# A change to a kernel

A Trainium2 kernel in raw Bass. Each change is traced through the code before it is run; then its result is given, and at the end why.

## The inputs

The reference program's inputs, by name, type and shape:

~~~text
x: float32 [8, 256, 512]
ctx_2048: float32 [8, 256, 512]
L0_attn_Wq: float32 [16, 512, 32]
L0_attn_bq: float32 [16, 32]
L0_attn_Wk: float32 [16, 512, 32]
L0_attn_bk: float32 [16, 32]
L0_attn_Wv: float32 [16, 512, 32]
L0_attn_bv: float32 [16, 32]
L0_attn_Wo: float32 [512, 512]
L0_attn_bo: float32 [512]
L0_xattn_ssm_kernel: float32 [32, 512]
L0_xattn_D: float32 [32]
L0_ffn_router_weight: float32 [8, 512]
L0_ffn_gate_up_proj: float32 [8, 704, 512]
L0_ffn_down_proj: float32 [8, 512, 352]
L0_ffn_sh_gate_w: float32 [1408, 512]
L0_ffn_sh_up_w: float32 [1408, 512]
L0_ffn_sh_down_w: float32 [512, 1408]
L0_ffn_shared_gate_w: float32 [1, 512]
L1_attn_Wq: float32 [512, 512]
L1_attn_bq: float32 [512]
L1_attn_Wk: float32 [512, 128]
L1_attn_bk: float32 [128]
L1_attn_Wv: float32 [512, 128]
L1_attn_bv: float32 [128]
L1_attn_Wo: float32 [512, 512]
L1_attn_bo: float32 [512]
L1_xattn_Wq: float32 [512, 512]
L1_xattn_bq: float32 [512]
L1_xattn_Wk: float32 [512, 512]
L1_xattn_bk: float32 [512]
L1_xattn_Wv: float32 [512, 512]
L1_xattn_bv: float32 [512]
L1_xattn_Wo: float32 [512, 512]
L1_xattn_bo: float32 [512]
L1_ffn_w_gate: float32 [2048, 512]
L1_ffn_w_up: float32 [2048, 512]
L1_ffn_w_down: float32 [512, 2048]
~~~

## The kernel

This version passes the check below. Parts that the changes do not touch are left out, as marked.

~~~python
from contextlib import ExitStack
import numpy as np
import concourse.bass as bass
from concourse import mybir
from concourse.alu_op_type import AluOpType as ALU
F32 = mybir.dt.float32
F32R = mybir.dt.float32r
BF16 = mybir.dt.bfloat16
I32 = mybir.dt.int32
F8 = mybir.dt.float8e4
ACT = mybir.ActivationFunctionType
AX_X = mybir.AxisListType.X
P = 128
B, T, D = 8, 256, 512
NT = T // P
KC = D // P
# ... lines 17 to 21 left out
FI = 2048
# ... lines 23 to 27 left out
class Steps:
    def __init__(self, eng, sem, it, per_iteration):
        self.eng, self.sem, self.it, self.n, self.k = eng, sem, it, per_iteration, 0
# ... lines 31 to 34 left out
    def after(self, k=None):
        self.eng.wait_ge(self.sem, self.it * self.n + (self.k if k is None else k))
    def end(self):
        assert self.k == self.n, (self.k, self.n)
class Room:
    def __init__(self, nc, ctx, tag):
        self.nc, self.ctx, self.tag, self.sems = nc, ctx, tag, []
        ctx.callback(self.leave)
    def leave(self):
        if self.sems:
            self.nc.clear_and_free_semaphores(self.sems)
            self.nc.all_engine_barrier()
    def sb(self, name, shape, dt):
        return self.ctx.enter_context(self.nc.sbuf_tensor(f"{self.tag}_{name}", shape, dt))
    def ps(self, name, shape, dt):
        return self.ctx.enter_context(self.nc.psum_tensor(f"{self.tag}_{name}", shape, dt))
    def sem(self, name):
        self.sems.append(self.nc.alloc_semaphore(name=f"{self.tag}_{name}"))
        return self.sems[-1]
# ... lines 54 to 80 left out
def wait(eng, sem, count):
    if not isinstance(count, int) or count > 0:
        eng.wait_ge(sem, count)
def attention(nc, c, tag, kind, x_in, x_out, w, zero_x=None, zero_y=None):
# ... lines 85 to 90 left out
    with ExitStack() as ctx:
        room = Room(nc, ctx, tag)
        sb, sem = room.sb, room.sem
# ... lines 94 to 96 left out
        stage = sb("stage", [P, 2, KC, D], F32)
# ... lines 98 to 145 left out
        w_in = [sem(f"w_in{n}") for n in range(len(names))]
        w_hi, w_lo = sem("w_hi"), sem("w_lo")
# ... lines 148 to 172 left out
        if gqa:
# ... lines 174 to 177 left out
            FIRST = [("X", 0), ("X", 1), ("Q", 0), ("Q", 1), ("KV", 0), ("KV", 1), ("TQ", 0), ("TK", 0), ("N", 0), ("N", 1)]
        else:
# ... lines 180 to 183 left out
            FIRST = [("X", 0), ("X", 1), ("V", 0), ("V", 1), ("QK", 0), ("QK", 1), ("QK", 2), ("QK", 3), ("N", 0), ("N", 1)]
        STEADY = [j for step in JOBS for slot in step for j in slot]
# ... lines 186 to 188 left out
        class Round:
# ... lines 190 to 213 left out
            def count(self, job):
                return self.base + self.jobs.index(job) + 1
            def wait_done(self, eng, n):
                n = max(n, 0)
                by_act = copied_of(self.jobs[:n])
                wait(eng, job_done, self.done_base + n - by_act)
                if gqa:
                    wait(eng, job_copied, self.copied + by_act)
# ... lines 222 to 224 left out
            def done_before(self, job):
                if isinstance(self.b, int) and self.b <= 1:
                    before = FIRST if self.b == 0 else Round(0, has_prev=False).jobs
                elif not self.has_next:
                    before = Round(2, has_x=False).jobs
                else:
                    before = STEADY
# ... lines 232 to 258 left out
        def wait_emptied(eng, what, n, a, b, back=0, only_last=False):
# ... lines 260 to 265 left out
            if last or not only_last:
                wait(eng, act_emptied, b * ACT_RING + by_act)
            if not last or not only_last:
                wait(eng, dve_emptied, b * (RING - ACT_RING) + i - by_act)
# ... lines 270 to 281 left out
        def _(sp):
            def load(b):
                sp.dma_start(x_sb[:, :, :], batch_of(x_rows, b)).then_inc(x_loaded, 16)
                if cross:
                    wait(sp, c_lo, b)
                    sp.dma_start(c_sb[:, :, :], w["ct"][bass.ds(b, 1)].rearrange("o (k p) t -> p (o k) t", p=P)).then_inc(c_loaded, 16)
            def run(r):
                if not r.units and r.has_next:
                    load(0)
                    for n, name in enumerate(names):
                        if n >= 2:
                            sp.wait_ge(w_lo, n - 1)
                        sp.dma_start(stage[:, n % 2, :, 0:width[name]],
                                     w[name].rearrange("(k p) n -> p k n", p=P)).then_inc(w_in[n], 16)
# ... lines 296 to 308 left out
                if r.has_x:
                    sp.wait_ge(job_full, r.base if r.units else r.count(("X", 1)))
                    load(r.b + 2)
                if r.units:
                    wait(sp, xr_used, r.b)
# ... lines 314 to 328 left out
        def _(pool):
# ... lines 330 to 333 left out
            def run(r):
# ... lines 335 to 356 left out
                def take_values():
# ... lines 358 to 360 left out
                    wait(pool, v_last_ready, b)
# ... lines 362 to 421 left out
        def _(pe):
            def run(r):
# ... lines 424 to 445 left out
                def weights(name):
                    if not r.units:
                        pe.wait_ge(w_lo, names.index(name) + 1)
                def do(job):
# ... lines 450 to 459 left out
                    if what in ("X", "N"):
                        if i == 0:
                            pe.wait_ge(x_loaded, (r.count_x(job) - 1) // NT * 16 + 16 if not r.units else b * 16 + 48)
# ... lines 463 to 494 left out
                def scores(g):
# ... lines 496 to 501 left out
                    for pairs in ([[0], [1]] if gqa else [[0, 1]]):
                        wait(pe, exp_ready, (b * NG + g) * 2 - 1 + pairs[-1])
# ... lines 504 to 524 left out
                def values(g, b):
# ... lines 526 to 531 left out
                    for s in range(NT):
                        first = next(tt for tt in range(NT) if s * P < keys[tt])
# ... lines 534 to 541 left out
                if not r.units:
# ... lines 543 to 549 left out
                    if r.has_next:
                        pe.wait_ge(w_lo, len(names))
# ... lines 552 to 563 left out
        def _(act):
            def run(r):
                b = r.b
                def split_context(b):
                    act.wait_ge(c_loaded, b * 16 + 16)
                    if r.units:
                        act.wait_ge(job_full, r.count(("QK", 3)))
                    elif b:
                        act.wait_ge(job_full, r.count(("QK", 3)))
                    nc.scalar.activation(cT[0][:, :, :], c_sb[:, :, :], ACT.Copy).then_inc(c_hi, 1)
                def split_x(job):
                    i = job[1]
                    ps, _ = r.bank(job)
                    act.wait_ge(job_full, r.count(job))
                    nc.scalar.activation(xT[0][:, :, i * P:(i + 1) * P],
                                         ps.rearrange("p (k t) -> p k t", t=P), ACT.Copy).then_inc(job_hi, 1)
# ... lines 580 to 588 left out
                def copy_turned(g, p, b):
# ... lines 590 to 592 left out
                    nc.scalar.activation(pT_sb[:, g % 2, h, 0:PT_COLS], ring_ps[:, bank, 0:PT_COLS],
                                         ACT.Copy).then_inc(act_emptied, 1)
                def copy_rotated(job):
                    ps, _ = r.bank(job)
                    act.wait_ge(job_full, r.count(job))
                    nc.scalar.activation((qT if job[0] == "TQ" else kT)[:, :, :], ps.bitcast(BF16).rearrange("p (k t) -> p k t", t=T),
                                         ACT.Copy).then_inc(job_copied, 1)
                def scale_rows():
                    act.wait_ge(shift_ready, b)
                    wait(act, y_stored, 16 * b - 16)
# ... lines 603 to 606 left out
                if not r.units:
# ... lines 608 to 611 left out
                    if r.has_next:
                        if cross:
                            split_context(0)
                        for n, name in enumerate(names):
                            act.wait_ge(w_in[n], 16)
                            nc.scalar.activation(W[name][0][:, :, :], stage[:, n % 2, :, 0:width[name]],
                                                 ACT.Copy).then_inc(w_hi, 1)
# ... lines 619 to 646 left out
        def _(dve):
            def run(r):
                b = r.b
                def empty(job):
# ... lines 651 to 654 left out
                    dve.wait_ge(job_full, r.count(job))
# ... lines 656 to 663 left out
                    elif what == "V":
                        wait(dve, v_ready, 2 * b + 2)
# ... lines 666 to 668 left out
                    elif what == "KV":
                        wait(dve, v_ready, 2 * b + 2)
                        for dst, n in ((k_sb, slice(0, KV)), (v_new, slice(KV, 2 * KV))):
                            last = nc.vector.tensor_tensor(dst[:, i, :], ps[:, n], bkv_row[:, n], ALU.add)
                    elif what == "Y":
                        if i == 0:
                            dve.wait_ge(xr_ready, b * NT)
                            wait(dve, y_ready, b - 1)
# ... lines 677 to 748 left out
                if not r.units:
# ... lines 750 to 754 left out
                    if r.has_next:
                        for n, name in enumerate(names):
                            dve.wait_ge(w_hi, n + 1)
                            nc.vector.tensor_tensor(W[name][1][:, :, :], stage[:, n % 2, :, 0:width[name]],
                                                    W[name][0][:, :, :].bitcast(F32), ALU.subtract).then_inc(w_lo, 1)
# ... lines 760 to 809 left out
def convolution(nc, c, tag, x_in, x_out, kernels, gains, keys, strips, route):
    with ExitStack() as outer:
        room = Room(nc, outer, tag)
        sb, sem = room.sb, room.sem
# ... lines 814 to 818 left out
        with ExitStack() as ctx:
# ... lines 820 to 838 left out
            t_ps = [y_ps[:, u, 0, :].rearrange("p (k t) -> p k t", t=P) for u in range(2)]
# ... lines 840 to 901 left out
            def _(act):
                rows = [bass.AP(strips[a].tensor, strips[a].offset, [[PAD + D, CH], [1, P], [1, D]]) for a in range(2)]
                def head(h, u):
# ... lines 905 to 907 left out
                    nc.scalar.activation(kk_hl[0][:, u], kk[:, u], ACT.Copy).then_inc(hi, 1)
                act.wait_ge(gained, 1)
                nc.scalar.activation(taps_hl[0][:, :], taps[:, :], ACT.Copy).then_inc(taps_hi, 1)
# ... lines 911 to 914 left out
                nc.scalar.activation(qT[:, :, :, CW:CX, :], qT[:, :, :, 0:CX - CW, :], ACT.Copy).then_inc(wrapped, 1)
# ... lines 916 to 991 left out
        with ExitStack() as ctx:
            room = Room(nc, ctx, tag + "c")
            sb, ps, sem = room.sb, room.ps, room.sem
            assert N == TILES
            R = 4
# ... lines 997 to 1003 left out
            router = sb("router", [P, KC, E + 1], F32)
            centred = sb("centred", [P, KC, E + 1], F32)
            logits = sb("logits", [P, TILES, E + 1], F32)
# ... lines 1007 to 1009 left out
            iota = sb("iota", [P, E], F32)
            before = sb("before", [P, P], BF16)
            ones = sb("ones", [P, P], BF16)
            taken = sb("taken", [P, TILES, E], BF16)
            gap = sb("gap", [P, 2, TILES], F32)
            rank = sb("rank", [P, TILES, E], F32)
            row = sb("row", [P, 2, TILES, E], F32)
            rowf = sb("rowf", [P, 2, TILES], F32)
            count_i = sb("count_i", [P, E], I32)
            units = sb("units", [P, E], F32)
            first = sb("first", [P, E], F32)
            r_ps = ps("r_ps", [P, R, D], F32)
            l_ps = ps("l_ps", [P, TILES, E + 1], F32)
# ... lines 1023 to 1042 left out
            def _(pool):
                def add(n):
                    if n >= R:
                        pool.wait_ge(scored, n - R + 1)
                    half = slice(n % NT * (CH // NT), (n % NT + 1) * (CH // NT))
# ... lines 1048 to 1054 left out
                nc.gpsimd.memset(before[:, :], 1.0).then_inc(consts, 1)
                nc.gpsimd.iota(iota[:, :], pattern=[[1, E]], base=0, channel_multiplier=0,
                               allow_small_or_imprecise_dtypes=True).then_inc(consts, 1)
                pool.wait_ge(consts, 4)
                nc.gpsimd.affine_select(out=before[:, :], in_=before[:, :], compare_op=ALU.is_gt, fill=0.0, base=0,
# ... lines 1060 to 1070 left out
            def _(pe):
                pe.wait_ge(router_in, 16)
                pe.wait_ge(consts, 1)
                for k in range(KC):
                    last = nc.tensor.matmul(m_ps[:, 0:E + 1], mean_of[:, :], router[:, k, :], start=k == 0, stop=k == KC - 1)
# ... lines 1076 to 1096 left out
                for n in range(TILES):
                    last = nc.tensor.matmul(n_ps[:, 0:E], ones[:, :], taken[:, n, :], start=n == 0, stop=n == TILES - 1)
                last.then_inc(ranked, 1)
                for d in range(TILES - 1, 0, -1):
                    nc.tensor.matmul(rank_ps[:, d * E:TILES * E], ones[:, :], flat[:, 0:(TILES - d) * E],
                                     start=d == TILES - 1, stop=False, skip_group_check=True)
                nc.tensor.matmul(rank_ps[:, 0:TILES * E], before[:, :], flat, start=False, stop=True,
                                 skip_group_check=True).then_inc(ranked, 1)
            @block.vector
            def _(dve):
                dve.wait_ge(averaged, 1)
                average = m_ps[:, 0:E + 1].rearrange("p (o e) -> p o e", o=1).to_broadcast([P, KC, E + 1])
# ... lines 1109 to 1136 left out
                def step(ins):
                    st.done(ins)
                    st.after()
# ... lines 1140 to 1142 left out
                step(nc.vector.tensor_tensor(logits[:, :, :], l_ps[:, :, :],
                                             rstd[:, :].rearrange("p (n o) -> p n o", o=1).to_broadcast([P, TILES, E + 1]), ALU.mult))
                for n in range(TILES):
                    last = nc.vector.max(top[:, n, :], logits[:, n, 0:E])
                step(last)
                for n in range(TILES):
                    last = nc.vector.max_index(index[:, n, :], top[:, n, :], logits[:, n, 0:E])
                step(last)
                wide = [P, TILES, E]
# ... lines 1152 to 1162 left out
                nc.vector.tensor_copy(gap[:, 1, :], logits[:, :, E]).then_inc(gapped, 1)
                dve.wait_ge(ranked, 1)
                step(nc.vector.tensor_scalar(count_i[:, :], n_ps[:, 0:E], float(ROWS - 1), None, ALU.add))
                step(nc.vector.tensor_scalar(count_i[:, :], count_i[:, :], 8, None, ALU.arith_shift_right))
                step(nc.vector.tensor_scalar(units[:, :], count_i[:, :], 1.0, None, ALU.max))
                step(nc.vector.memset(first[:, 0:1], 0.0))
                for e in range(1, E):
                    step(nc.vector.tensor_tensor(first[:, e:e + 1], first[:, e - 1:e], units[:, e - 1:e], ALU.add))
                nc.vector.tensor_copy(route.table[:, 0:E], units[:, :])
                nc.vector.tensor_copy(route.table[:, E:2 * E], first[:, :])
# ... lines 1173 to 1176 left out
                begin = first[:, :].rearrange("p (o e) -> p o e", o=1).to_broadcast(wide)
                dve.wait_ge(ranked, 2)
                step(nc.vector.scalar_tensor_tensor(rank[:, :, :], begin, float(ROWS),
                                                    rank_ps[:, 0:TILES * E].rearrange("p (n e) -> p n e", e=E), ALU.mult, ALU.add))
# ... lines 1181 to 1192 left out
E = 8
ROWS = 256
UT = ROWS // P
EC = 3
SC = 11
TOKENS = B * T
UNITS = 2 * TOKENS // ROWS + E - 1
SORTED = (UNITS + 1 + TOKENS // ROWS) * ROWS
TILES = TOKENS // P
class Route:
    def __init__(self, room, router):
        self.router = router
        self.hot = [room.sb(f"hot{a}", [P, TILES, E], F32) for a in range(2)]
# ... lines 1206 to 1208 left out
        self.table = room.sb("table", [P, 2 * E], I32)
class Mlp:
    def __init__(self, nc, room, c, chunks):
        self.nc, self.c, self.F = nc, c, chunks
        sb, ps, sem = room.sb, room.ps, room.sem
        self.x_sb = sb("x_sb", [P, UT, D], F32)
        self.xT = (sb("xT_hi", [P, KC, ROWS], F32R), sb("xT_lo", [P, KC, ROWS], F32R))
        self.g_sb = sb("g_sb", [P, 3, ROWS], F32)
        self.h_sb = sb("h_sb", [P, 3, ROWS], F32)
        self.h = (sb("h_hi", [P, 3, ROWS], F32R), sb("h_lo", [P, 3, ROWS], F32R))
        self.gu_ps = ps("gu_ps", [P, 3, 2, ROWS], F32)
        self.t_ps = ps("t_ps", [P, KC, ROWS], F32)
# ... lines 1221 to 1224 left out
        self.multiplied, self.h_lo, self.h_used = sem("multiplied"), sem("h_lo"), sem("h_used")
        self.h_hi = sem("h_hi")
        self.o_used = sem("o_used")
    def ring_free(self, eng, sem, s, f):
        last = f - 3 if f >= 3 else max(x for x in range(self.F) if x % 3 == f) - self.F
        eng.wait_ge(sem, s * self.F + last + 1 + 3)
    def turn(self, pe, s):
        pe.wait_ge(self.x_in, s * 16 + 16)
        pe.wait_ge(self.xT_lo, s + 1)
        for t in range(UT):
            for k in range(KC):
                last = self.nc.tensor.transpose(self.t_ps[:, k, t * P:(t + 1) * P], self.x_sb[:, t, k * P:(k + 1) * P],
# ... lines 1237 to 1248 left out
    def down(self, pe, s, f, w):
# ... lines 1250 to 1256 left out
        last.then_inc(self.h_used, 1)
    def output_full(self, dve, s):
        dve.wait_ge(self.h_used, s * self.F + self.F + 3)
    def split_x_hi(self, act, s):
        act.wait_ge(self.turned, s + 1)
        self.nc.scalar.activation(self.xT[0][:, :, :], self.t_ps[:, :, :], ACT.Copy).then_inc(self.xT_hi, 1)
    def silu(self, act, s, f):
        act.wait_ge(self.gu_full, s * self.F + f + 1)
        self.ring_free(act, self.multiplied, s, f)
        self.nc.scalar.activation(self.g_sb[:, f % 3, :], self.gu_ps[:, f % 3, 0, :], ACT.Silu).then_inc(self.gated, 1)
    def split_h_hi(self, act, s, f):
        act.wait_ge(self.multiplied, s * self.F + f + 4)
        self.ring_free(act, self.h_used, s, f)
        self.nc.scalar.activation(self.h[0][:, f % 3, :], self.h_sb[:, f % 3, :], ACT.Copy).then_inc(self.h_hi, 1)
    def split_x_lo(self, dve, s):
        dve.wait_ge(self.xT_hi, s + 1)
        self.nc.vector.tensor_tensor(self.xT[1][:, :, :], self.t_ps[:, :, :], self.xT[0][:, :, :].bitcast(F32),
# ... lines 1274 to 1283 left out
class MxWeights:
    def __init__(self, nc, room, weights, out, per):
        sb, sem = room.sb, room.sem
        self.nc, self.weights, self.out, self.PER = nc, weights, out, per
        assert per % 2 == 0
# ... lines 1289 to 1293 left out
        self.w_in = [sem(f"mx_w_in{u}") for u in range(2)]
# ... lines 1295 to 1298 left out
    def _load(self, sp, n, u):
        sp.dma_start(self.w_sb[:, u, :], self.weights[bass.ds(n, 1)].rearrange("o p i -> (o p) i")).then_inc(self.w_in[u], 16)
# ... lines 1301 to 1322 left out
    def scale(self, dve, s, j):
        v, u = self.nc.vector, j % 2
        w, power = self.w_sb[:, u, :].rearrange("p (b e) -> p b e", e=MXB), self.block_scale[:, u, :]
        dve.wait_ge(self.w_in[u], (s * (self.PER // 2) + j // 2) * 16 + 16)
# ... lines 1327 to 1348 left out
        pool.wait_ge(self.w_out[u], (s * (self.PER // 2) + j // 2) * 16 + 16)
        g.tensor_tensor(self.w16[:, u, :].rearrange("p (b e) -> p b e", e=MXB), w.rearrange("p (b e) -> p b e", e=MXB),
                        self._wide(self.block_scale[:, u, :]), ALU.mult).then_inc(self.quantised, 1)
# ... lines 1352 to 1364 stand in the diff
        row_sb = sb("row_sb", [P, 2, D], F32)
        place_now = [sb(f"place_now{a}", [P, 2], I32) for a in range(2)]
        w_in = [sem(f"w_in{u}") for u in range(2)]
        w_hi, w_lo = sem("w_hi"), sem("w_lo")
# ... lines 1369 to 1372 left out
        quant = MxWeights(nc, room, mx_weights, mx_quantised, NW // (TOKENS // ROWS))
# ... lines 1374 to 1376 left out
        NU = TOKENS // ROWS
        @block.sync
        def _(sp):
            def load(s):
                sp.wait_ge(m.turned, s)
                sp.dma_start(m.x_sb[:, :, :], xu[bass.ds(s, 1)].rearrange("o p t d -> (o p) t d")).then_inc(m.x_in, 16)
# ... lines 1383 to 1386 left out
            def unit(s, with_weights):
                j = 0
                if with_weights:
                    for f in range(SC):
                        sp.wait_ge(w_lo, f + 1)
                        sp.dma_start(stage[:, f % 2, :], w["shared"][:, f, :]).then_inc(w_in[f % 2], 16)
                        if f == 0:
                            quant.begin_transfers(sp)
                        if f >= 4 and f % 2 == 0 and j < quant.PER:
# ... lines 1396 to 1401 stand in the diff
                sp.dma_start(yu[bass.ds(s, 1)].rearrange("o p t d -> (o p) t d"), o_sb[:, :, :]).then_inc(stored, 16)
                load_residual(s + 1)
            sp.sem_inc(stored, 16)
            sp.dma_start(xr_sb[:, :, :], xu[0]).then_inc(xr_in, 16)
            unit(0, True)
            with sp.Fori(1, NU - 1) as s:
                unit(s, False)
            sp.wait_ge(m.turned, NU)
            sp.dma_start(m.x_sb[:, :, :], xu[0]).then_inc(m.x_in, 16)
            for j in range(quant.PER):
                quant.transfers(sp, NU - 1, j, more=j < quant.PER - 2)
            quant.end_transfers(sp, NU)
# ... lines 1414 to 1419 stand in the diff
                n = i * 2 + u
                if not fresh:
                    pool.wait_ge(sent[u], i * 32)
# ... lines 1423 to 1433 left out
            def steps(i, fresh):
                assert NU == TILES // 2
# ... lines 1436 to 1440 left out
            with pool.Fori(1, NU) as i:
                steps(i, False)
            for u in range(2):
# ... lines 1444 to 1449 stand in the diff
                    pe.wait_ge(w_lo, f + 3)
                    m.up(pe, s, f, wu)
                    if f >= 2:
                        m.down(pe, s, f - 2, wd)
                m.turn(pe, s + 1)
                m.down(pe, s, SC - 2, wd)
                m.down(pe, s, SC - 1, wd)
        @block.scalar
        def _(act):
            def split_weights(f):
                act.wait_ge(w_in[f % 2], f // 2 * 16 + 16)
                nc.scalar.activation(wu[0][:, f].rearrange("p k n -> p (k n)"), stage[:, f % 2, 0:KC * 2 * P], ACT.Copy)
                nc.scalar.activation(wd[0][:, f, :], stage[:, f % 2, KC * 2 * P:], ACT.Copy).then_inc(w_hi, 1)
            def unit(s, with_weights):
                for f in range(SC):
                    if with_weights and f + 2 < SC:
                        split_weights(f + 2)
                    m.silu(act, s, f)
                    if f >= 1:
                        m.split_h_hi(act, s, f - 1)
                m.split_h_hi(act, s, SC - 1)
                m.split_x_hi(act, s + 1)
# ... lines 1472 to 1474 left out
            unit(0, True)
            with act.Fori(1, NU) as s:
                unit(s, False)
        @block.vector
        def _(dve):
            dve.sem_inc(w_lo, 2)
            dve.sem_inc(m.xT_lo, 1)
            dve.sem_inc(m.multiplied, 3)
            dve.sem_inc(m.h_used, 3)
            dve.sem_inc(m.h_lo, 3)
            dve.sem_inc(m.o_used, 1)
            def split_weights(f):
                dve.wait_ge(w_hi, f + 1)
                nc.vector.tensor_tensor(wu[1][:, f].rearrange("p k n -> p (k n)"), stage[:, f % 2, 0:KC * 2 * P],
                                        wu[0][:, f].rearrange("p k n -> p (k n)").bitcast(F32), ALU.subtract)
                nc.vector.tensor_tensor(wd[1][:, f, :], stage[:, f % 2, KC * 2 * P:], wd[0][:, f, :].bitcast(F32),
                                        ALU.subtract).then_inc(w_lo, 1)
            pieces = [(n // 2, n % 2) for n in range(2 * quant.PER)]
            ahead = len(pieces) - (SC - 1)
# ... lines 1494 to 1496 left out
            def unit(s, with_weights):
                quantise(s, pieces[:ahead])
                for f in range(SC):
                    if with_weights and f + 2 < SC:
                        split_weights(f + 2)
                    m.multiply(dve, s, f)
                    if f >= 1:
                        m.split_h_lo(dve, s, f - 1)
                    quantise(s, pieces[ahead + f:ahead + f + 1])
                m.split_h_lo(dve, s, SC - 1)
                m.split_x_lo(dve, s + 1)
                m.output_full(dve, s)
                dve.wait_ge(stored, s * 16 + 16)
                dve.wait_ge(xr_in, s * 16 + 16)
                for t in range(UT):
                    gate = shared_gate[:, bass.ds(s * UT + t, 1)]
                    nc.vector.scalar_tensor_tensor(o_sb[:, t, :], m.o_ps[:, t, :], gate, xr_sb[:, t, :],
                                                   ALU.mult, ALU.add).then_inc(gated_out, 1)
                dve.wait_ge(gated_out, s * UT + UT)
                dve.sem_inc(m.o_used, 1)
# ... lines 1517 to 1520 left out
            unit(0, True)
            with dve.Fori(1, NU) as s:
                unit(s, False)
    with ExitStack() as ctx:
# ... lines 1525 to 1539 stand in the diff
        copied, stored = sem("copied"), sem("stored")
        apart = sem("apart")
# ... lines 1542 to 1559 stand in the diff
                sp.wait_ge(m.turned, s)
                sp.dma_start(m.x_sb[:, :, :], xu[bass.ds(s, 1)].rearrange("o p t d -> (o p) t d")).then_inc(m.x_in, 16)
            sp.dma_start(m.x_sb[:, :, :], xu[0]).then_inc(m.x_in, 16)
            sp.sem_inc(stored, 16)
            def unit(s, u):
# ... lines 1565 to 1571 stand in the diff
            sp.sem_inc(apart, 1)
        @block.gpsimd
        def _(pool):
            pool.sem_inc(w_used, 2)
            def load(e, n):
                pool.sem_inc(apart, 1)
                pool.dma_start(wraw[:, piece[n]],
# ... lines 1579 to 1585 stand in the diff
                    nc.gpsimd.tensor_copy(whl[u][0][:, piece[n]], wraw[:, piece[n]]).then_inc(w_hi, 1)
                    pool.wait_ge(w_hi, e * PIECES + n + 1)
                    nc.gpsimd.tensor_tensor(whl[u][1][:, piece[n]], wraw[:, piece[n]],
                                            whl[u][0][:, piece[n]].bitcast(F32), ALU.subtract).then_inc(w_split, 1)
# ... lines 1590 to 1598 stand in the diff
            with pool.Fori(1, E // 2 - 1) as i:
                split(i * 2, 0)
                split(i * 2 + 1, 1)
            split(E - 2, 0)
            split(E - 1, 1, last=True)
        @block.tensor
        def _(pe):
            m.turn(pe, 0)
            def unit(s, u):
                for f in range(EC):
                    m.up(pe, s, f, wu[u])
# ... lines 1610 to 1624 stand in the diff
                m.silu(act, s, 0)
                m.silu(act, s, 1)
                m.split_h_hi(act, s, 0)
                m.silu(act, s, 2)
# ... lines 1629 to 1635 stand in the diff
            dve.sem_inc(m.multiplied, 3)
            dve.sem_inc(m.h_used, 3)
            dve.sem_inc(m.h_lo, 3)
# ... lines 1639 to 1645 stand in the diff
            def unit(s, u):
                m.multiply(dve, s, 0)
                m.multiply(dve, s, 1)
                m.split_h_lo(dve, s, 0)
                m.multiply(dve, s, 2)
                m.split_h_lo(dve, s, 1)
                m.split_h_lo(dve, s, 2)
                m.split_x_lo(dve, s + 1)
                m.output_full(dve, s)
                dve.wait_ge(stored, s * 16 + 16)
# ... lines 1656 to 1662 stand in the diff
        N = TILES
        x_sb = sb("x_sb", [P, N, D], F32)
        e_sb = [sb(f"e{a}_sb", [P, N, D], F32) for a in range(2)]
        stats = sb("stats", [P, N, 6], F32)
# ... lines 1667 to 1672 left out
        first, second, stat, mean_ready = sem("first"), sem("second"), sem("stat"), sem("mean_ready")
# ... lines 1674 to 1687 left out
        def _(pool):
            def gather(n):
                for a in range(2):
                    nc.gpsimd.indirect_dma_start(
                        out=e_sb[a][:, n, :], out_offset=None, in_=sorted_y[0:UNITS * ROWS, :],
                        in_offset=bass.IndirectOffsetOnAxis(ap=place[a][:, n:n + 1], axis=0)).then_inc(gathered[n], 16)
            def root(m):
                pool.wait_ge(var_ready, m + 1)
                two = slice(2 * m, 2 * m + 2)
# ... lines 1697 to 1711 left out
        def _(dve):
# ... lines 1713 to 1718 left out
            def variance(m):
                two = slice(2 * m, 2 * m + 2)
                dve.wait_ge(mean_ready, 2 * m + 2)
                nc.vector.tensor_scalar(veps[:, two], mv[:, two, 1], LN_EPS, None, ALU.add).then_inc(var_ready, 1)
            def shifts(m):
                two = slice(2 * m, 2 * m + 2)
# ... lines 1725 to 1727 left out
            for n in range(N + 8):
                if n < N:
                    dve.wait_ge(x_loaded[n // 2], 16)
                    dve.wait_ge(gathered[n], 32)
                    add(0, n, x_sb[:, n, :], first)
                if 1 <= n <= N:
                    mean(n - 1)
                if n < N:
                    dve.wait_ge(first, n + 1)
# ... lines 1737 to 1744 left out
def moe_layout(a):
    def pairs(gate, up, chunks):
        both = np.zeros((2, chunks * P, D), np.float32)
# ... lines 1748 to 1753 left out
    shared = np.concatenate([pairs(a["L0_ffn_sh_gate_w"], a["L0_ffn_sh_up_w"], SC), downs(a["L0_ffn_sh_down_w"], SC)], 2)
    inner = a["L0_ffn_down_proj"].shape[2]
    gu, dn = a["L0_ffn_gate_up_proj"], a["L0_ffn_down_proj"]
    experts = np.stack([np.concatenate([pairs(gu[e, :inner], gu[e, inner:], EC).reshape(P, -1),
                                        downs(dn[e], EC).reshape(P, -1)], 1) for e in range(E)])
    router = np.concatenate([a["L0_ffn_router_weight"], a["L0_ffn_shared_gate_w"]])
    router = router.reshape(E + 1, KC, P).transpose(2, 1, 0).reshape(P, -1)
    return {"shared": shared, "experts": experts, "router": router}
def mx_ffn(nc, c, tag, x_in, x_out, weights):
    WB = 4
    NJ = FI // 512
    N = B * NT
    with ExitStack() as outer:
        wT = Room(nc, outer, tag).sb("wT", [P, NW, KC, P], BF16)
        with ExitStack() as ctx:
            room = Room(nc, ctx, tag + "w")
            sb, sem = room.sb, room.sem
            R = 4
            w16 = sb("w16", [P, R, WB, D], BF16)
            t_ps = room.ps("t_ps", [P, 2, WB, KC * P], BF16)
            w_in = [sem(f"w_in{u}") for u in range(R)]
# ... lines 1775 to 1780 left out
            assert STEPS % R == 0
            @block.sync
            def _(sp):
                def load(n, u):
                    sp.dma_start(w16[:, u], w_tiles[bass.ds(n, 1)].rearrange("o p t i -> (o p) t i")).then_inc(w_in[u], 16)
                for u in range(R):
                    load(u, u)
                with sp.Fori(1, STEPS // R) as i:
                    for u in range(R):
                        sp.wait_ge(turned, i * R + u - R + 1)
                        sp.sem_inc(apart, 1)
                        load(i * R + u, u)
            @block.tensor
            def _(pe):
                pe.sem_inc(copied[0], 1)
                pe.sem_inc(copied[1], 1)
                with pe.Fori(0, STEPS // R) as i:
                    for u in range(R):
                        pe.wait_ge(w_in[u], i * 16 + 16)
                        pe.wait_ge(copied[u % 2], i * (R // 2) + u // 2 + 1)
                        for t in range(WB):
                            for k in range(KC):
                                last = nc.tensor.transpose(t_ps[:, u % 2, t, k * P:(k + 1) * P],
                                                           w16[:, u, t, k * P:(k + 1) * P], c.ident16[:, :])
                        last.then_inc(turned, 1)
            def into_wT(n, u):
                return (wT[:, bass.ds(n * WB, WB)].rearrange("p t k o -> p (t k o)"), t_ps[:, u].rearrange("p t i -> p (t i)"))
            @block.scalar
            def _(act):
                with act.Fori(0, STEPS // 2) as i:
                    act.wait_ge(turned, i * 2 + 1)
                    act.sem_inc(apart, 1)
                    nc.scalar.activation(*into_wT(i * 2, 0), ACT.Copy).then_inc(copied[0], 1)
            @block.vector
            def _(dve):
                with dve.Fori(0, STEPS // 2) as i:
                    dve.wait_ge(turned, i * 2 + 2)
                    nc.vector.tensor_scalar(*into_wT(i * 2 + 1, 1), 1.0, None, ALU.mult).then_inc(copied[1], 1)
        with ExitStack() as ctx:
            room = Room(nc, ctx, tag + "f")
# ... lines 1821 to 1826 left out
            NQ = NJ // 2
            inner = sb("inner", [P, 2, 1024], F32)
            iq = sb("iq", [P, NJ, 512], BF16)
# ... lines 1830 to 1840 left out
            y_sb = sb("y_sb", [P, D], F32)
            stats = sb("stats", [P, 6], F32)
            mv = sb("mv", [P, 2], F32)
            veps = sb("veps", [P, 1], F32)
# ... lines 1845 to 1851 stand in the diff
            x_quant, x_turned, x_copied = sem("x_quant"), sem("x_turned"), sem("x_copied")
            gu_full, gated, inner_ready = sem("gu_full"), sem("gated"), sem("inner_ready")
            i_quant, i_turned, i_copied = sem("i_quant"), sem("i_turned"), sem("i_copied")
            down_step, summed = sem("down_step"), sem("summed")
# ... lines 1856 to 1865 left out
            def _(sp):
                def load(i, u):
                    n = i * 2 + u
                    sp.wait_ge(x_quant, n + 1)
                    sp.dma_start(x_sb[:, u, :], x_rows[bass.ds(n, 1)].rearrange("o p d -> (o p) d")).then_inc(x_in_sem[u], 16)
# ... lines 1871 to 1877 left out
                def steps(i, stores=(True, True), loads=True):
                    for u in range(2):
                        if loads:
                            load(i + 1, u)
# ... lines 1882 to 1885 left out
                load(0, 0)
                load(0, 1)
                steps(0, stores=(False, False))
                steps(1, stores=(False, True))
                with sp.Fori(2, N // 2 - 1) as i:
# ... lines 1891 to 1896 left out
            def _(pool):
# ... lines 1898 to 1901 left out
                def steps(n, u, twice_before=True, twice_after=True):
# ... lines 1903 to 1906 left out
                    if twice_before:
# ... lines 1908 to 1913 left out
                steps(0, 0, twice_before=False)
                steps(1, 1, twice_before=False)
                with pool.Fori(1, N // 2 - 1) as i:
# ... lines 1917 to 1921 left out
                root(N - 1)
            @block.tensor
            def _(pe):
# ... lines 1925 to 1931 stand in the diff
                def gate_up(n, u, j):
                    s = n * NJ + j
                    if j == 0:
# ... lines 1935 to 1942 left out
                def turn_i(n, j):
                    s = n * NJ + j
                    pe.wait_ge(i_quant, n * NQ + j // 2 + 1)
                    pe.wait_ge(i_copied, s + 1)
                    for k in range(KC):
                        last = nc.tensor.transpose(t_ps[:, j % 2, k * P:(k + 1) * P], iq[:, j, k * P:(k + 1) * P], c.ident16[:, :])
                    last.then_inc(i_turned, 1)
                def down(n, u, j):
                    s = n * NJ + j
                    pe.wait_ge(i_copied, s + 3)
                    if j == 0:
                        pe.wait_ge(summed, n + 1)
                    for k in range(KC):
                        w = wT[:, 32:48, k, :].rearrange("p (r q) o -> p r q o", q=NJ)[:, :, j, :]
                        last = nc.tensor.matmul(d_ps[:, u, :].rearrange("p (r o) -> p r o", o=P), iqT[:, j % 2, k, :], w,
                                                start=j == 0 and k == 0, stop=j == NJ - 1 and k == KC - 1)
# ... lines 1959 to 1972 stand in the diff
                steps(1, 1, True, False)
                with pe.Fori(1, N // 2 - 1) as i:
                    steps(i * 2, 0, True, True)
                    steps(i * 2 + 1, 1, True, True)
                steps(N - 2, 0, True, True)
                steps(N - 1, 1, True, True, after=False)
                turn_i(N - 2, NJ - 1)
                down(N - 2, 0, NJ - 1)
                turn_i(N - 1, 0)
                for j in range(NJ):
                    if j < NJ - 1:
                        turn_i(N - 1, j + 1)
                    down(N - 1, 1, j)
            @block.scalar
            def _(act):
                act.sem_inc(x_copied, 1)
                act.sem_inc(i_copied, 2)
                act.sem_inc(down_step, 2)
                def copy_x(n, u):
                    act.wait_ge(x_turned, n + 1)
                    nc.scalar.activation(xqT[:, u].rearrange("p k t -> p (k t)"), x_ps, ACT.Copy).then_inc(x_copied, 1)
                def silu(n, j):
                    s = n * NJ + j
                    act.wait_ge(gu_full, s + 1)
                    act.wait_ge(inner_ready, s + 1)
                    nc.scalar.activation(g_sb[:, j % 2, :], gu_ps[:, j % 2, 0, :], ACT.Silu).then_inc(gated, 1)
                def copy_i(n, j):
                    s = n * NJ + j
                    act.wait_ge(i_turned, s + 1)
                    act.wait_ge(down_step, s + 1)
# ... lines 2003 to 2015 stand in the diff
                with act.Fori(1, N // 2 - 1) as i:
                    steps(i * 2, 0, True, True)
                    steps(i * 2 + 1, 1, True, True)
                steps(N - 2, 0, True, True)
                steps(N - 1, 1, True, True, after=False)
                copy_i(N - 2, NJ - 1)
                for j in range(NJ):
                    copy_i(N - 1, j)
            @block.vector
            def _(dve):
# ... lines 2026 to 2052 left out
                def rescale_pair(n, q):
                    wait(dve, i_copied, n * NJ + 2 * q)
# ... lines 2055 to 2058 left out
                def rescale_x(n):
                    wait(dve, x_turned, n)
                    dve.sem_inc(idle, 1)
                    rescale(x_place, n, xq[:, :], x_quant)
                def add_residual(n, i, u):
                    dve.wait_ge(res_in[u], i * 16 + 16)
                    dve.wait_ge(down_step, n * NJ + NJ + 2)
# ... lines 2066 to 2081 left out
                def product(n, j):
                    dve.wait_ge(gated, n * NJ + j + 1)
                    nc.vector.tensor_tensor(inner[:, j // 2, j % 2 * 512:(j % 2 + 1) * 512], g_sb[:, j % 2, :], gu_ps[:, j % 2, 1, :],
                                            ALU.mult).then_inc(inner_ready, 1)
                def steps(n, i, u, behind=3, after=True, twice_after=True):
                    for q in range(NQ):
# ... lines 2088 to 2090 left out
                        if q == 0:
                            if after:
# ... lines 2093 to 2097 left out
                            if after:
# ... lines 2099 to 2111 left out
                        dve.wait_ge(inner_ready, n * NJ + 2 * q + 4)
# ... lines 2113 to 2138 left out
                with dve.Fori(2, N // 2 - 1) as i:
# ... lines 2140 to 2142 left out
                steps(N - 1, N // 2 - 1, 1, after=False, twice_after=False)
# ... lines 2144 to 2177 left out
def build(nc, dram, out):
    with ExitStack() as ctx:
        c = Consts(Room(nc, ctx, "const"))
        fill_consts(nc, c)
        scratch = lambda name, rows: nc.dram_tensor(name, (rows, D), F32, kind="Internal").ap()
        x = [dram["x"]] + [scratch(f"x{n}", TOKENS) for n in range(1, 6)] + [out]
# ... lines 2184 to 2188 left out
        with ExitStack() as kept:
            route = Route(Room(nc, kept, "moe"), dram["moe_router"])
            convolution(nc, c, "conv", x[1], x[2], **part("conv_"), strips=strips, route=route)
            moe(nc, c, "moe", x[2], x[3], part("moe_"), sorted_x, sorted_y, scratch("shared_sum", TOKENS),
# ... lines 2193 to 2196 left out
def kernel(**inputs):
# ... lines 2198 to 2200 left out
    arrays = {"x": a["x"].reshape(TOKENS, D)}
# ... lines 2202 to 2209 left out
    out = nc.dram_tensor("out_y", (TOKENS, D), F32, kind="ExternalOutput").ap()
# ... lines 2211 to 2213 left out
~~~

## The check

Each version is built for the chip and then run in the instruction-level simulator with its race detector on. The run must end, and the outputs must be finite and agree with the reference within bounds. A version can fail by a data race, a semaphore race, a deadlock, NaN or inf, wrong values, a read of memory that it has not written, or a refusal by the build. The simulator fills memory that was never written with NaN and refuses most reads of bytes that still belong to an earlier tile.

## Change 1, to the kernel above

~~~diff
--- before.py
+++ after.py
@@ -1352,13 +1352,21 @@
 def moe(nc, c, tag, x_in, x_out, w, sorted_x, sorted_y, shared_sum, mx_weights, mx_quantised, route):
     place, weight, shared_gate, table = route.place, route.weight, route.shared_gate, route.table
     x_rows = x_in.rearrange("(n p) d -> n p d", p=P)
+    WN = EC * (KC * 2 * P + D)
+    PIECES = 3
+    piece = [slice(n * WN // PIECES, (n + 1) * WN // PIECES) for n in range(PIECES)]
+    EARLY = 2
+    assert KC * 2 * P + D == WN // PIECES
+    count, first_unit = [], []
+    kept = ExitStack()
+    stage = Room(nc, kept, tag + "k").sb("stage", [P, EARLY, KC * 2 * P + D], F32)
     with ExitStack() as ctx:
         room = Room(nc, ctx, tag + "s")
         sb, sem = room.sb, room.sem
         m = Mlp(nc, room, c, SC)
         wu = (sb("wu_hi", [P, SC, KC, 2 * P], F32R), sb("wu_lo", [P, SC, KC, 2 * P], F32R))
         wd = (sb("wd_hi", [P, SC, D], F32R), sb("wd_lo", [P, SC, D], F32R))
-        stage = sb("stage", [P, 2, KC * 2 * P + D], F32)
+        early_in = sem("early_in")
         o_sb = sb("o_sb", [P, UT, D], F32)
         xr_sb = sb("xr_sb", [P, UT, D], F32)
         xr_in = sem("xr_in")
@@ -1396,6 +1404,10 @@
                             quant.transfers(sp, s, j, more=True)
                             j += 1
                 load(s + 1)
+                if with_weights:
+                    sp.wait_ge(w_lo, SC + 2)
+                    for n in range(EARLY):
+                        sp.dma_start(stage[:, n, :], w["experts"][0][:, piece[n]]).then_inc(early_in, 16)
                 for j in range(j, quant.PER):
                     quant.transfers(sp, s, j, more=True)
                 sp.wait_ge(gated_out, s * UT + UT)
@@ -1414,6 +1426,7 @@
             sp.wait_ge(gated_out, NU * UT)
             sp.dma_start(yu[NU - 1], o_sb[:, :, :]).then_inc(stored, 16)
             sp.wait_ge(stored, NU * 16 + 16)
+            sp.wait_ge(early_in, EARLY * 16)
         @block.gpsimd
         def _(pool):
             def send(i, u, fresh):
@@ -1444,6 +1457,9 @@
                 pool.wait_ge(sent[u], TILES // 2 * 32)
         @block.tensor
         def _(pe):
+            for e in range(E):
+                count.append(pe.value_load(table[0:1, e:e + 1], min_val=1, max_val=TOKENS // ROWS))
+                first_unit.append(pe.value_load(table[0:1, e + E:e + E + 1], min_val=0, max_val=UNITS - 1))
             m.turn(pe, 0)
             with pe.Fori(0, NU) as s:
                 for f in range(SC):
@@ -1525,15 +1541,12 @@
         room = Room(nc, ctx, tag + "e")
         sb, sem = room.sb, room.sem
         m = Mlp(nc, room, c, EC)
-        WN = EC * (KC * 2 * P + D)
         UPN = EC * KC * 2 * P
         wraw = sb("wraw", [P, WN], F32)
         whl = [(sb(f"w{u}_hi", [P, WN], F32R), sb(f"w{u}_lo", [P, WN], F32R)) for u in range(2)]
         wu = [tuple(x[:, 0:UPN].rearrange("p (f k n) -> p f k n", f=EC, k=KC) for x in whl[u]) for u in range(2)]
         wd = [tuple(x[:, UPN:].rearrange("p (f n) -> p f n", f=EC) for x in whl[u]) for u in range(2)]
         o_sb = sb("o_sb", [P, UT, D], F32)
-        PIECES = 3
-        piece = [slice(n * WN // PIECES, (n + 1) * WN // PIECES) for n in range(PIECES)]
         w_in = [sem(f"w_in{n}") for n in range(PIECES)]
         w_hi, w_split = sem("w_hi"), sem("w_split")
         w_used = sem("w_used")
@@ -1542,18 +1555,14 @@
         block = ctx.enter_context(nc.Block())
         xu = sorted_x.rearrange("(s t p) d -> s p t d", p=P, t=UT)
         yu = sorted_y.rearrange("(s t p) d -> s p t d", p=P, t=UT)
-        def for_units(eng, begin_expert, unit, end_expert=None):
+        def for_units(eng, unit):
             with eng.Fori(0, E // 2) as i:
                 for u in range(2):
                     e = i * 2 + u
-                    begin_expert(e, u)
                     n = eng.value_load(table[0:1, bass.ds(e, 1)], min_val=1, max_val=TOKENS // ROWS)
                     s0 = eng.value_load(table[0:1, bass.ds(e + E, 1)], min_val=0, max_val=UNITS - 1)
                     with eng.Fori(0, n) as j:
                         unit(eng.snap(s0 + j, min_val=0, max_val=UNITS - 1), u)
-                    if end_expert:
-                        end_expert(s0 + n)
-        nothing = lambda e, u: None
         @block.sync
         def _(sp):
             def load(s):
@@ -1565,7 +1574,7 @@
                 load(s + 1)
                 sp.wait_ge(copied, s + 1)
                 sp.dma_start(yu[bass.ds(s, 1)].rearrange("o p t d -> (o p) t d"), o_sb[:, :, :]).then_inc(stored, 16)
-            for_units(sp, nothing, unit)
+            for_units(sp, unit)
             n = sp.value_load(table[0:1, E - 1:E], min_val=1, max_val=TOKENS // ROWS)
             s0 = sp.value_load(table[0:1, 2 * E - 1:2 * E], min_val=0, max_val=UNITS - 1)
             sp.wait_ge(stored, (s0 + n) * 16 + 16)
@@ -1579,7 +1588,7 @@
                                w["experts"][bass.ds(e, 1)].rearrange("o p n -> (o p) n")[:, piece[n]]).then_inc(w_in[n], 16)
             def split(e, u, last=False):
                 for n in range(PIECES):
-                    pool.wait_ge(w_in[n], e * 16 + 16)
+                    pool.wait_ge(w_in[n], e * 16 + (0 if n < EARLY else 16))
                     if n == 0:
                         pool.wait_ge(w_used, e + 1)
                     pool.sem_inc(apart, 1)
@@ -1590,9 +1599,11 @@
                     if not last:
                         pool.wait_ge(w_split, e * PIECES + n + 1)
                         load(e + 1, n)
-            for n in range(PIECES):
+            for n in range(EARLY, PIECES):
                 load(0, n)
-            for n in range(PIECES):
+            for n in range(EARLY):
+                load(1, n)
+            for n in range(EARLY, PIECES):
                 pool.wait_ge(w_split, n + 1)
                 load(1, n)
             split(1, 1)
@@ -1610,15 +1621,20 @@
                 m.turn(pe, s + 1)
                 for f in range(EC):
                     m.down(pe, s, f, wd[u])
-            def end_expert(units):
-                pe.wait_ge(m.h_used, units * EC + 3)
+            for e in range(E):
+                n, s0 = count[e], first_unit[e]
+                pe.wait_ge(w_split, e * PIECES + PIECES)
+                with pe.Fori(0, n) as j:
+                    unit(pe.snap(s0 + j, min_val=0, max_val=UNITS - 1), e % 2)
+                pe.wait_ge(m.h_used, (s0 + n) * EC + 3)
                 pe.sem_inc(w_used, 1)
-            for_units(pe, lambda e, u: pe.wait_ge(w_split, e * PIECES + PIECES), unit, end_expert)
         @block.scalar
         def _(act):
             for n in range(PIECES):
-                act.wait_ge(w_in[n], 16)
-                nc.scalar.activation(whl[0][0][:, piece[n]], wraw[:, piece[n]], ACT.Copy).then_inc(w_hi, 1)
+                if n >= EARLY:
+                    act.wait_ge(w_in[n], 16)
+                first = stage[:, n, :] if n < EARLY else wraw[:, piece[n]]
+                nc.scalar.activation(whl[0][0][:, piece[n]], first, ACT.Copy).then_inc(w_hi, 1)
                 if n == 0:
                     m.split_x_hi(act, 0)
             def unit(s, u):
@@ -1629,7 +1645,7 @@
                 m.split_h_hi(act, s, 1)
                 m.split_h_hi(act, s, 2)
                 m.split_x_hi(act, s + 1)
-            for_units(act, nothing, unit)
+            for_units(act, unit)
         @block.vector
         def _(dve):
             dve.sem_inc(m.xT_lo, 1)
@@ -1639,7 +1655,8 @@
             dve.sem_inc(m.o_used, 1)
             for n in range(PIECES):
                 dve.wait_ge(w_hi, n + 1)
-                nc.vector.tensor_tensor(whl[0][1][:, piece[n]], wraw[:, piece[n]],
+                first = stage[:, n, :] if n < EARLY else wraw[:, piece[n]]
+                nc.vector.tensor_tensor(whl[0][1][:, piece[n]], first,
                                         whl[0][0][:, piece[n]].bitcast(F32), ALU.subtract).then_inc(w_split, 1)
                 if n == 0:
                     m.split_x_lo(dve, 0)
@@ -1656,7 +1673,8 @@
                 nc.vector.tensor_copy(o_sb[:, :, :], m.o_ps[:, :, :]).then_inc(copied, 1)
                 dve.wait_ge(copied, s + 1)
                 dve.sem_inc(m.o_used, 1)
-            for_units(dve, nothing, unit)
+            for_units(dve, unit)
+    kept.close()
     with ExitStack() as ctx:
         room = Room(nc, ctx, tag + "g")
         sb, sem = room.sb, room.sem
@@ -1845,7 +1863,7 @@
             rstd = sb("rstd", [P, 1], F32)
             gu_ps = room.ps("gu_ps", [P, 2, 2, 512], F32)
             t_ps = room.ps("t_ps", [P, 2, 1024], BF16)
-            x_ps = t_ps[:, 1, 512:1024]
+            x_ps = t_ps[:, 0, 512:1024]
             d_ps = room.ps("d_ps", [P, 2, 512], F32)
             x_in_sem = [sem(f"x_loaded{u}") for u in range(2)]
             res_in = [sem(f"res_in{u}") for u in range(2)]
@@ -1925,7 +1943,7 @@
                 def turn_x(n, u):
                     pe.wait_ge(x_quant, n + 3)
                     pe.wait_ge(x_copied, n + 1)
-                    wait(pe, i_copied, (n - 1) * NJ)
+                    wait(pe, i_copied, (n - 1) * NJ + 1)
                     for k in range(KC):
                         last = nc.tensor.transpose(x_ps[:, k * P:(k + 1) * P], xq[:, k * P:(k + 1) * P], c.ident16[:, :])
                     last.then_inc(x_turned, 1)
@@ -1959,14 +1977,16 @@
                     last.then_inc(down_step, 1)
                 def steps(n, u, before, twice_before, after=True):
                     for j in range(NJ):
+                        if j and before:
+                            turn_i(n - 1, j - 1)
+                        if not j and twice_before:
+                            turn_i(n - 2, NJ - 1)
                         gate_up(n, u, j)
                         if j == 3 and after:
                             turn_x(n + 1, 1 - u)
                         if j and before:
-                            turn_i(n - 1, j - 1)
                             down(n - 1, 1 - u, j - 1)
                         if not j and twice_before:
-                            turn_i(n - 2, NJ - 1)
                             down(n - 2, u, NJ - 1)
                 turn_x(0, 0)
                 steps(0, 0, False, False)
@@ -2003,13 +2023,13 @@
                     nc.scalar.activation(iqT[:, j % 2].rearrange("p k t -> p (k t)"), t_ps[:, j % 2, 0:512], ACT.Copy).then_inc(i_copied, 1)
                 def steps(n, u, before, twice_before, after=True):
                     for j in range(NJ):
-                        silu(n, j)
-                        if j == 3 and after:
-                            copy_x(n + 1, 1 - u)
                         if j and before:
                             copy_i(n - 1, j - 1)
                         if not j and twice_before:
                             copy_i(n - 2, NJ - 1)
+                        silu(n, j)
+                        if j == 3 and after:
+                            copy_x(n + 1, 1 - u)
                 copy_x(0, 0)
                 steps(0, 0, False, False)
                 steps(1, 1, True, False)
~~~

### Trace

1. Inventory.
- `stage` moves to `kept`: `[P,2,1536]` F32, alive through the shared and expert phases.
- `sp` adds a wait `w_lo >= SC+2`, two expert DMAs on `early_in`, and an end wait of 32.
- `pe` loads 16 table values into `count` and `first_unit`.
- `for_units` loses its begin and end hooks; `pe` unrolls eight experts.
- `pool` drops `load(0,0)` and `load(0,1)`, issues `load(1,0)` and `load(1,1)` early, and changes the `w_in` wait.
- `act` and `dve` read `stage` for pieces 0 and 1.
- `mx_ffn`: `x_ps` moves to bank 0 of `t_ps`, its `i_copied` wait rises by 1, and `turn_i`/`copy_i` move ahead of `gate_up`/`silu`.

2. Shapes and lifetime. KC*2*P + D = 1024+512 = 1536, WN = 4608 and WN//3 = 1536, so the assertion holds and each piece matches a `stage` slot. `kept` opens before the shared room and closes after the expert room, a nested order. Its Room owns no semaphores, so `leave` emits nothing; the expert room's own `leave` already has a barrier. Growth is 12,288 bytes in the expert phase. The printed buffers there are 18,432 + 73,728 + 4,096 + 4,096 + 8,192 + 3,072 + 3,072 + 6,144 = 120,832. With `stage` that is 133,120, well below the roughly 208 KiB the Trainium skill's SBUF page gives; the small route and constant tiles have room.

3. Could the early DMA overwrite shared weights still being read? `w_lo` starts at 2 and each `split_weights` adds one, 11 in all, so 13 = SC+2 means the last subtract is complete. Each subtract waited `w_hi`, which follows both ACT reads of that slot. Both readers are behind the wait.

4. Can the new `sp` wait deadlock? It needs `split_weights(10)`, issued by `dve` at f=8. Before it come quantise pieces up to index 9, that is j=4 (PER = 48/8 = 6, `ahead` = 2). In the f loop `sp` has already run `transfers` for j=0,1,2,3 at f=4,6,8,10. The `w_out[0]` target for j=4 is 48; the begin credit and the stores of j=0 and j=2 would supply it. The transfer bodies are left out, but a two-slot ring takes load 4 from transfer 2, which precedes the wait. `load(1)` also precedes it, so PE's next turn is fed. The f<=8 products need PE, ACT and `w_lo` up to 11 or below, none behind this `sp` wait.

5. Who fills `stage` before the expert phase? Both DMAs raise `early_in` to 32; `sp` waits for the total 32 before its block ends, so the shared semaphore is only tested at its full sum. The room's barrier then orders ACT and DVE. ACT's first activation on `stage[:,0,:]` therefore needs no `w_in` wait.

6. Expert counts. `w_in[0]` and `w_in[1]` get 16 from `load(1,n)`, and `split(1,1)` waits 1*16+0 = 16. For e=4 the target is 64 after loads 1 to 4. For e=7 it is 112 after seven loads. `w_in[2]` gets load 0 and load 1: split 1 waits 32. ACT waits `w_in[2] >= 16`, and `load(1,2)` is issued only after `w_split >= 3`, so only `load(0,2)` can meet it.

7. Does `load(1,0)` overwrite live `wraw` bytes? Expert 0's pieces 0 and 1 are now read only from `stage`, by both ACT and DVE. Piece 2 is read from `wraw`, and its reload waits `w_split >= 3`, after DVE's third subtract, which itself waited ACT's `w_hi` 3.
Could Pool increments mix with DVE's in `w_split`? Pool passes that same wait at 3 before `split(1,1)`. The same argument covers `w_hi`.

8. PE values. `table` is written in the convolution's block, completed before `moe`. Indices e and e+E span 0 to 15. The unrolled loop waits `w_split` 3e+3, runs `unit(..., e % 2)`, waits `h_used` at (s0+n)*3+3, then increments `w_used`, as the hooks did. Sixteen values stay live in PE registers across blocks; the Trainium skill does not say how many fit, and no printed line shows a limit. Local names `first` and `count` shadow nothing used in those functions.

9. PSUM bank of `x_ps`. Each `t_ps` slot is 1024 bf16 = 2048 bytes, one bank. The PSUM page says TensorE writing a bank × quadrant while ScalarE reads it collides, disjoint columns included. In steps(n), j=3, PE runs `turn_i(n-1,2)` into bank 0, then `turn_x(n+1)` also into bank 0. Is `copy_i(n-1,2)` still reading? The wait is n*4+1. `i_copied` starts at 2, and that copy is number 4n-1, giving 4n+1. The wait closes it exactly. For n=1 it is 5 (three copies); `turn_x(1)` needs 1 and 2 is there; `turn_x(0)` gives -3 and is skipped; n=14 gives 57.

10. Next writers after `turn_x(n+1)`. `turn_i(n-1,3)` goes to bank 1, guarded by `i_copied` 4n, the copy of (n-1,1). `copy_x` reads bank 0 meanwhile, a different bank. The next bank 0 write is `turn_i(n,0)`, after `gate_up(n+1,0)`, which consumes `xqT` and so needs `copy_x(n+1)` finished; its j==0 wait lines are left out. The old bank 1 would have met `turn_i(n-1,3)` ahead of that gate, which the move avoids.

11. Does the reordering form a cycle? `copy_i(n-1,j-1)` needs down index 4n+j-7: for j=1 that is down(n-2,2), for j=2 down(n-2,3), issued in step n j=0. All are earlier on PE. `down(n-1,2)` needs 4n+1, the copy ACT has issued before `silu(n,3)`. `turn_i` at j=1 needs copy (n-2,2), from step n-1.

12. `i_quant` is the remaining dependency: `turn_i(n-1,0)` now precedes `gate_up(n,1)` and `turn_i(n-1,2)` precedes `gate_up(n,3)`. A hang would need DVE to place those rescales behind product(n,1) or product(n,3). `rescale_pair(n-1,1)` waits 4n-2, the copy of (n-2,3), which ACT makes at step n j=0, so an early slot in step n is possible. The calls in DVE's `steps` are left out; the printed lines show no cycle.

13. Weighing. Semaphore totals, buffer lifetimes and bank ownership all agree. The riskiest new access is `turn_x` into bank 0, closed by `wait(pe, i_copied, (n - 1) * NJ + 1)`. The residual risks are the unseen DVE order, which would be a hang, and the live registers. The forecast is a pass.

Verdict before the run: it passes the check (chance of passing: 82 in 100).

### Result

The version passed the check. It also gave the right result on a Trainium2 chip.

## Why change 1 passed

A near version failed with a data race:

~~~text
PsumBankConflict: PSUM bank conflict (core 0): Activation READ(mxf_t_ps) and the earlier PE WRITE(mxf_t_ps) both use PSUM bank 5, partitions 0-31, and nothing orders them: the earlier instruction is PE instruction #12534 and engine Activation is only synchronized with PE instructions through #12526.
Prior Instruction I-16117 :  PE Matmult out=[dt.bfloat16@mxf_t_ps_set+1408:[[2048, 128], [1, 128]]] in=[dt.bfloat16@const_ident16_set:[[128, 128], [1, 128]], dt.bfloat16@mxf_iq_set+1920:[[2048, 128], [1, 128]]] start_tensor_calc=True stop_tensor_calc=True is_transpose=True tile_size=(128, 128) tile_position=(0, 0)  update:S[mxf_i_turned]++1
[cut]
~~~

From that version to this one:

~~~diff
--- before.py
+++ after.py
@@ -1864,5 +1864,5 @@
             gu_ps = room.ps("gu_ps", [P, 2, 2, 512], F32)
             t_ps = room.ps("t_ps", [P, 2, 1024], BF16)
-            x_ps = t_ps[:, 1, 512:1024]
+            x_ps = t_ps[:, 0, 512:1024]
             d_ps = room.ps("d_ps", [P, 2, 512], F32)
             x_in_sem = [sem(f"x_loaded{u}") for u in range(2)]
@@ -1944,5 +1944,5 @@
                     pe.wait_ge(x_quant, n + 3)
                     pe.wait_ge(x_copied, n + 1)
-                    wait(pe, i_copied, (n - 1) * NJ)
+                    wait(pe, i_copied, (n - 1) * NJ + 1)
                     for k in range(KC):
                         last = nc.tensor.transpose(x_ps[:, k * P:(k + 1) * P], xq[:, k * P:(k + 1) * P], c.ident16[:, :])
~~~

The most fragile place is `x_ps` sharing a bank with the `turn_i` outputs, since `turn_i` now runs ahead of `gate_up`. On PE, `turn_x(n + 1)` is followed by `down(n-1,2)` and then `turn_i(n-1,3)`, which writes slot 1 before the next step's first `gate_up`. Its wait, `i_copied` at 4n, covers `copy_i(n-1,1)` and says nothing of `copy_x`.

In the near version `x_ps` lay in slot 1. The message's write at +1408 is 1024+384 (slot 1, k=3), read from iq +1920 = 3*512+384 (j=3), so it is a `turn_i` with j=3. The Activation read is likely `copy_x`. #12526 is likely the last `turn_x` transpose: four `down` matmuls and four transposes lead to #12534.

`x_ps = t_ps[:, 0, 512:1024]` leaves that write in the other bank. The next slot 0 write, `turn_i(n,0)`, follows `gate_up(n+1,0)`, which consumes what `copy_x` produced; its wait is not printed. The move adds a need: `copy_i(n-1,2)` reads slot 0 just before. `wait(pe, i_copied, (n - 1) * NJ + 1)` gives 4n+1 for `turn_x(n + 1)`: 2 initial plus 4n-1 copies, exactly that copy.

The rule, one engine per PSUM bank and quadrant at a time, comes from the Trainium skill's PSUM page and the message.

The trace in hindsight. The forecast was right. Steps 9 and 10 decided it: 4n+1 covers `copy_i(n-1,2)`, and step 10 named the very conflict of the near version, "The old bank 1 would have met `turn_i(n-1,3)` ahead of that gate". Step 4 rested on left-out transfer bodies, step 10 on the left-out `j == 0` wait of `gate_up`, step 12 on the left-out calls in DVE's `steps`. The completed run settles the hang doubts of steps 4 and 12, and the successful build settles the live registers of step 8. The unprinted wait in step 10 is supported by the checker's pass and the right result on the chip.

To carry over. When PE transposes are moved ahead of a matmul whose wait also kept another engine's PSUM read apart, list for each bank the next writer and last reader again. When a tile then changes bank, recount its wait for the last read of the new bank.
